# Channel normalisation split across three engines, with reordered loads on the sync queue

A Trainium2 kernel in raw Bass, reviewed for correctness before it was run.

## The reference

~~~python
import numpy as np
import jax
import jax.numpy as jnp
def _softmax(x, axis=-1):
    return jax.nn.softmax(x, axis=axis)
def _gelu(x):
    return jax.nn.gelu(x, approximate=True)
def _silu(x):
    return jax.nn.silu(x)
def _sigmoid(x):
    return jax.nn.sigmoid(x)
def _layernorm(x, axis=-1, eps=1e-5):
    m = jnp.mean(x, axis=axis, keepdims=True)
    v = jnp.var(x, axis=axis, keepdims=True)
    return (x - m) / jnp.sqrt(v + eps)
def _scatter_add(tgt, idx, src, axis=0):
    return tgt.at[idx].add(src)
def _segment_sum(src, seg, n):
    return jax.ops.segment_sum(src, seg, n)
kernel_name = 'mk_metaformer_d1_conv_nhwc96_1182cf'
def setup_inputs(seed: int = 0):
    np.random.seed(seed)
    _w = jnp.asarray
    def _rec_inputs():
        import jax
        import jax.numpy as jnp
        _gk = jax.random.key(seed)
        x = 0.0001108 + 1 * jax.random.normal(jax.random.fold_in(_gk, 1), (32, 112, 112, 96), jnp.float32)
        return x
    x = _rec_inputs()
    def _L0_conv_setup():
        import jax, jax.numpy as jnp
        import numpy as np
        CH = 96
        key = jax.random.key(seed)
        x = jax.random.normal(key, (32, 112, 112, CH), dtype=jnp.float32)
        base = jnp.array([[1.0, 0.0, -1.0], [0.0, 1.0, 0.0], [-1.0, 0.0, 1.0]], dtype=jnp.float32)
        kernel = jnp.tile(base[:, :, None, None], (1, 1, 1, CH))
        return {'x': x, 'kernel': kernel}
    _L0_conv_all = _L0_conv_setup()
    _L0_conv_in = {k: v for k, v in _L0_conv_all.items() if k in ('kernel', )}
    del _L0_conv_all
    def _L0_ffn_setup():
        import jax, jax.numpy as jnp
        import numpy as np
        def _float_quantize(x, exp_bits, man_bits):
            bias = 2 ** (exp_bits - 1) - 1
            _, e = jnp.frexp(x)
            e = e - 1
            e = jnp.maximum(e, 1 - bias)
            scale = jnp.exp2((e - man_bits).astype(x.dtype))
            q = jnp.round(x / scale) * scale
            max_val = jnp.asarray((2.0 - 2.0 ** (-man_bits)) * 2.0 ** bias, x.dtype)
            q = jnp.where(jnp.abs(q) > max_val, jnp.sign(q) * jnp.inf, q)
            return jnp.where(x == 0, jnp.zeros_like(x), q)
        EXP_MUL, MAN_MUL = (5, 2)
        EXP_ACC, MAN_ACC = (5, 10)
        q_mul = lambda x: _float_quantize(x, EXP_MUL, MAN_MUL)
        q_acc = lambda x: _float_quantize(x, EXP_ACC, MAN_ACC)
        def _qlinear(x, W, b):
            y = q_acc(jnp.einsum('bsk,nk->bsn', q_mul(x), q_mul(W)))
            return q_acc(y + q_mul(b))
        key = jax.random.key(seed)
        ks = jax.random.split(key, 5)
        n_embd, hidden = (96, 4 * 96)
        B, S = (16, 4096)
        s_in = 1.0 / np.sqrt(n_embd)
        s_h = 1.0 / np.sqrt(hidden)
        return {'x': jax.random.normal(ks[0], (B, S, n_embd), jnp.float32), 'W1': jax.random.normal(ks[1], (hidden, n_embd), jnp.float32) * s_in, 'b1': jax.random.normal(ks[2], (hidden,), jnp.float32) * s_in, 'W2': jax.random.normal(ks[3], (n_embd, hidden), jnp.float32) * s_h, 'b2': jax.random.normal(ks[4], (n_embd,), jnp.float32) * s_h}
    _L0_ffn_all = _L0_ffn_setup()
    _L0_ffn_in = {k: v for k, v in _L0_ffn_all.items() if k in ('W1', 'b1', 'W2', 'b2', )}
    del _L0_ffn_all
    return {
        "x": x,
        "L0_conv_kernel": _L0_conv_in["kernel"],
        "L0_ffn_W1": _L0_ffn_in["W1"],
        "L0_ffn_b1": _L0_ffn_in["b1"],
        "L0_ffn_W2": _L0_ffn_in["W2"],
        "L0_ffn_b2": _L0_ffn_in["b2"],
    }
def reference(x, L0_conv_kernel, L0_ffn_W1, L0_ffn_b1, L0_ffn_W2, L0_ffn_b2):
    import jax
    import jax.numpy as jnp
    def _L0_conv_ref(x, kernel):
        import jax, jax.numpy as jnp
        import numpy as np
        CH = 96
        y = jax.lax.conv_general_dilated(x, kernel, window_strides=(1, 1), padding='SAME', dimension_numbers=('NHWC', 'HWIO', 'NHWC'), feature_group_count=CH)
        return y + x
    def _L0_ffn_ref(x, W1, b1, W2, b2):
        import jax, jax.numpy as jnp
        import numpy as np
        def _float_quantize(x, exp_bits, man_bits):
            bias = 2 ** (exp_bits - 1) - 1
            _, e = jnp.frexp(x)
            e = e - 1
            e = jnp.maximum(e, 1 - bias)
            scale = jnp.exp2((e - man_bits).astype(x.dtype))
            q = jnp.round(x / scale) * scale
            max_val = jnp.asarray((2.0 - 2.0 ** (-man_bits)) * 2.0 ** bias, x.dtype)
            q = jnp.where(jnp.abs(q) > max_val, jnp.sign(q) * jnp.inf, q)
            return jnp.where(x == 0, jnp.zeros_like(x), q)
        EXP_MUL, MAN_MUL = (5, 2)
        EXP_ACC, MAN_ACC = (5, 10)
        q_mul = lambda x: _float_quantize(x, EXP_MUL, MAN_MUL)
        q_acc = lambda x: _float_quantize(x, EXP_ACC, MAN_ACC)
        def _qlinear(x, W, b):
            y = q_acc(jnp.einsum('bsk,nk->bsn', q_mul(x), q_mul(W)))
            return q_acc(y + q_mul(b))
        h = jax.nn.relu(_qlinear(x, W1, b1))
        y = _qlinear(h, W2, b2)
        return y
    def _gn(v, G=32, eps=1e-5):
        B_, H_, W_, C_ = v.shape
        g = v.reshape(B_, H_, W_, G, C_ // G)
        m = jnp.mean(g, axis=(1, 2, 4), keepdims=True)
        s = jnp.var(g, axis=(1, 2, 4), keepdims=True)
        return ((g - m) / jnp.sqrt(s + eps)).reshape(v.shape)
    def _ln_c(v, eps=1e-6):
        m = jnp.mean(v, axis=-1, keepdims=True)
        s = jnp.var(v, axis=-1, keepdims=True)
        return (v - m) / jnp.sqrt(s + eps)
    def _ln_t(v, eps=1e-5):
        m = jnp.mean(v, axis=-1, keepdims=True)
        s = jnp.var(v, axis=-1, keepdims=True)
        return (v - m) / jnp.sqrt(s + eps)
    def _to_tokens(v):
        B_, H_, W_, C_ = v.shape
        return v.reshape(B_, H_ * W_, C_)
    def _from_tokens(t, like):
        return t.reshape(like.shape)
    x = x + _L0_conv_ref(_ln_c(x), L0_conv_kernel)
    t = _to_tokens(x)
    t = t + _L0_ffn_ref(_ln_t(t), L0_ffn_W1, L0_ffn_b1, L0_ffn_W2, L0_ffn_b2)
    x = _from_tokens(t, x)
    return x
_drawn_inputs = setup_inputs
def setup_inputs(seed=0):
    import zlib
    import numpy as np
    out = dict(_drawn_inputs(seed))
    spreads = {}
    factors = {'L0_ffn_b2': 4.08}
    for name, (base, spread) in spreads.items():
        noise = np.random.default_rng([zlib.crc32(name.encode()), seed]).standard_normal(out[name].shape)
        drawn = base * np.exp(spread * noise) if base else spread * noise
        out[name] = jnp.asarray(drawn.astype(out[name].dtype))
    for name, factor in factors.items():
        out[name] = (out[name] * factor).astype(out[name].dtype)
    return out
~~~

## The kernel before

This version passed the check below.

~~~python
from contextlib import ExitStack
import concourse.bass as bass
from concourse import mybir
F32 = mybir.dt.float32
F16 = mybir.dt.float16
BF16 = mybir.dt.bfloat16
F8 = mybir.dt.float8e5
I16 = mybir.dt.int16
U16 = mybir.dt.uint16
ALU = mybir.AluOpType
ACT = mybir.ActivationFunctionType
DY = 3
DX = 3
PAIR = 2
CG = 1
TAPS = PAIR * DX
IMGS = 2
CW = 8
HALF = CW // 2
BAND_RING = 3
NORM_RING = 2
FFN_RING = 7
ACT_COLS = 6
EPS_C = 1e-6
EPS_T = 1e-5
ROUND8 = 2.0 ** 31
def metaformer(nc, x, conv_kernel, w1, b1, w2, b2, bands, out):
    B, H, W, C = x.shape
    HID = w1.shape[0]
    P = 128
    J = HID // P
    CHUNKS = W // CW
    UNIT = IMGS * CHUNKS
    GROUPS = C // PAIR
    NB = C * DX
    TOK = CW * H
    assert W % CW == 0 and C % PAIR == 0 and HID % P == 0 and HALF * H <= 512 and PAIR * IMGS * W <= 512
    assert B % IMGS == 0 and 2 * GROUPS % BAND_RING == 0
    assert 2 * UNIT % NORM_RING == 0 and 2 * UNIT % FFN_RING == 0
    with ExitStack() as ctx:
        def sb(name, shape, dt):
            return ctx.enter_context(nc.sbuf_tensor(name, shape, dt))
        def ps(name, shape, dt=F32):
            return ctx.enter_context(nc.psum_tensor(name, shape, dt))
        def sem(name):
            return ctx.enter_context(nc.semaphore(name))
        images = sb("images", [H, 2, IMGS, C, W], F32)
        xf = sb("xf", [P, FFN_RING, CW, C], F32)
        xn = sb("xn", [H, NORM_RING, CW, C], F32)
        band_ring = sb("band_ring", [H, BAND_RING, TAPS, H], F32)
        hid = sb("hid", [P, 2, J * TOK + P - H], F16)
        xt = sb("xt", [P, 2, TOK // 2], U16)
        xq = sb("xq", [H, 2, HALF, P], BF16)
        y = sb("y", [H, 2, CW, C], F16)
        w1t = sb("w1t", [C, HID], F16)
        w2t = sb("w2t", [P, J, C], F16)
        b1q = sb("b1q", [P, J], F32)
        b2q = sb("b2q", [H, C], F16)
        ident = sb("ident", [P, P], BF16)
        stats = sb("stats", [H, 2, 2, CW, 3], F32)
        std = sb("std", [H, 2, 2, CW], F32)
        rstd = sb("rstd", [H, 2, CW], F32)
        neg_mean = sb("neg_mean", [H, 2, CW], F32)
        eps = sb("eps", [H, 2], F32)
        conv_ps = ps("conv_ps", [P, 2, 512])
        hid_ps = ps("hid_ps", [P, 2, 2, 512])
        xt_ps = ps("xt_ps", [P, 1024], BF16)
        y_ps = ps("y_ps", [P, 512])
        rstd_t = xt_ps[0:H, 512:512 + 2 * CW].bitcast(F32)
        xq_8 = xq[:, :, :, :].bitcast(F8).rearrange("p b v (c o) -> p b v c o", o=2)
        xt_8 = xt[:, :, :].bitcast(F8).rearrange("p b (v h o) -> p b v o h", v=HALF, o=2)
        STAGED_FROM = UNIT
        QUARTERS = 4
        QGROUPS = GROUPS // QUARTERS
        QB = NB // QUARTERS
        band_stage = images[:, 1, :, :, :].rearrange("p i c w -> p (i c w)")[:, 0:2 * QB * H] \
            .rearrange("p (s g n h) -> p s g n h", s=2, g=QGROUPS, h=H)
        xf_flat = xf[:, :, :, :].rearrange("p r w c -> p (r w c)")
        free = [0]
        def staged(parts, n):
            a = xf_flat[0:parts, free[0]:free[0] + n]
            free[0] += n
            assert free[0] <= FFN_RING * CW * C
            return a
        ones = staged(H, 2 * H)
        PARTS = 3
        part_rows = [slice(32 * k, 32 * k + DY) for k in range(PARTS)]
        KP = 32 * (PARTS - 1) + DY
        shift = staged(KP, H).bitcast(BF16)
        is_centre = staged(KP, 1)
        taps_in = staged(KP, NB)
        taps = staged(KP, NB)
        part = staged(KP, NB).bitcast(BF16)[:, 0:NB]
        taps_16 = staged(KP, NB).bitcast(BF16)[:, 0:NB]
        w1f = staged(P, J * C).rearrange("p (j c) -> p j c", j=J)
        w2f = staged(C, HID)
        w_16 = staged(P, HID).bitcast(BF16)[:, 0:HID]
        w_8 = staged(P, HID).bitcast(F8)[:, 0:HID]
        b1_in = staged(P, J)
        b1_8 = staged(P, J).bitcast(F8)[:, 0:J]
        b2_in = staged(H, C)
        b2_8 = staged(H, C).bitcast(F8)[:, 0:C]
        SETUP_COLS = 4
        SETUPS = H // SETUP_COLS
        STEP_SETUPS = 5
        band_ps = [bank[0:H, 0:SETUP_COLS * QB] for bank in
                   (conv_ps[:, 0], conv_ps[:, 1], y_ps, *(hid_ps[:, k, u] for k in range(2) for u in range(2)))]
        BANKS = len(band_ps)
        w1_in, w2_in, small_in, taps_sem = sem("w1_in"), sem("w2_in"), sem("small_in"), sem("taps_in")
        consts = sem("consts")
        prep = sem("prep")
        w_mm, w_copied = sem("w_mm"), sem("w_copied")
        band_mm = sem("band_mm")
        band_col = [sem("band_col_dve"), sem("band_col_act")]
        bands_out = [sem(f"bands_out{i}") for i in range(QUARTERS)]
        xn_in = [sem(f"xn_in{i}") for i in range(NORM_RING)]
        xf_in = [sem(f"xf_in{i}") for i in range(FFN_RING)]
        x_out = [sem(f"x_out{i}") for i in range(FFN_RING)]
        band_in = [sem(f"band_in{i}") for i in range(BAND_RING)]
        conv_mm, conv_saved, with_conv = sem("conv_mm"), sem("conv_saved"), sem("with_conv")
        stats_t_done, std_t_done, rstd_t_done = sem("stats_t_done"), sem("std_t_done"), sem("rstd_t_done")
        stats_c_done, std_c_done, rstd_c_done = sem("stats_c_done"), sem("std_c_done"), sem("rstd_c_done")
        neg_done = sem("neg_done")
        normed = [sem("normed_act"), sem("normed_dve")]
        xq_done, xt_mm, xt_copied = sem("xq_done"), sem("xt_mm"), sem("xt_copied")
        hid_mm, hid_cast, hid_biased, hid_quant = sem("hid_mm"), sem("hid_cast"), sem("hid_biased"), sem("hid_quant")
        y_mm, y_cast, y_biased, summed = sem("y_mm"), sem("y_cast"), sem("y_biased"), sem("summed")
        LOOP = 2 * UNIT
        CONV_AT = -UNIT - 1
        NORM_AT = -LOOP - 2
        LOOP_AT = 5
        TOTAL = B * CHUNKS
        LAST = max(0, (TOTAL - LOOP - 4 - LOOP_AT) // LOOP)
        END = TOTAL + 3
        def ffn_in(t):
            return 0 <= t < TOTAL
        def norm_in(t):
            return 0 <= t + LOOP < TOTAL
        def conv_channels(t):
            m, k = divmod(t - CONV_AT, UNIT)
            return range(C * k // UNIT, C * (k + 1) // UNIT) if 0 <= m < B // IMGS else range(0)
        def saved_in(t, lo, hi):
            return [ch // PAIR for ch in conv_channels(t)[lo:hi] if ch % PAIR == PAIR - 1]
        def wait(eng, s, n):
            if not (isinstance(n, int) and n <= 0):
                eng.wait_ge(s, n)
        def chunk_at(e):
            k = e % CHUNKS
            return (e // UNIT) % 2, e // CHUNKS % IMGS, slice(CW * k, CW * k + CW)
        def dma_count(r, e, ring, per=LOOP):
            return (per // ring) * 16 * r + 16 * (e // ring + 1)
        def setups(c, t):
            n = STEP_SETUPS * (t - NORM_AT)
            return range(n, min(n + STEP_SETUPS, QUARTERS * SETUPS)) if c == t and n >= 0 else range(0)
        def run(eng, step):
            for c in range(NORM_AT - 1, LOOP_AT):
                step(0, c, c)
            if LAST:
                with eng.Fori(0, LAST) as r:
                    for c in range(LOOP_AT, LOOP_AT + LOOP):
                        step(r, c, c)
            for c in range(LOOP_AT, END - LOOP * LAST):
                step(LAST, c, LOOP * LAST + c)
        with nc.Block() as block:
            @block.gpsimd
            def _(pool):
                for i, v in enumerate((EPS_T, EPS_C)):
                    op = pool.memset(eps[:, i:i + 1], v)
                op.then_inc(consts, 1)
                pool.memset(ones, 1.0).then_inc(consts, 1)
                pool.memset(ident[:, :], 1.0).then_inc(consts, 1)
                pool.memset(shift, 0.0).then_inc(consts, 1)
                pool.memset(taps_16, 0.0).then_inc(consts, 1)
                pool.wait_ge(consts, 5)
                for k, rows in enumerate(part_rows):
                    if k:
                        pool.wait_ge(consts, 5 + 2 * k)
                    pool.affine_select(out=shift[rows, :], in_=ones[rows, :], pattern=[[1, 2 * H]],
                                       compare_op=ALU.is_equal, fill=0.0, base=-(H - 2),
                                       channel_multiplier=-1).then_inc(consts, 1)
                    pool.affine_select(out=is_centre[rows, :], in_=ones[rows, 0:1], pattern=[[1, 1]],
                                       compare_op=ALU.is_equal, fill=0.0, base=1,
                                       channel_multiplier=-1).then_inc(consts, 1)
                pool.wait_ge(consts, 11)
                pool.affine_select(out=ident[:, :], in_=ident[:, :], pattern=[[1, P]], compare_op=ALU.is_equal,
                                   fill=0.0, base=0, channel_multiplier=-1).then_inc(consts, 1)
                pool.memset(xq[:, :, :, C:P], 0.0).then_inc(consts, 1)
                pool.memset(hid[:, :, J * TOK:], 0.0).then_inc(consts, 1)
                def add_conv(r, e):
                    b, i, cols = chunk_at(e)
                    if e % UNIT == 0:
                        wait(pool, conv_saved, GROUPS * (2 * r + e // UNIT + 1))
                    pool.wait_ge(xf_in[e % FFN_RING], dma_count(r, e, FFN_RING))
                    x2 = xf[0:H, e % FFN_RING]
                    pool.tensor_tensor(x2, x2, images[:, b, i, :, cols].rearrange("p c w -> p w c"), ALU.add).then_inc(with_conv, 1)
                def add_ffn(r, e):
                    wait(pool, y_biased, LOOP * r + e + 1)
                    res = xf[0:H, e % FFN_RING]
                    pool.tensor_tensor(res, res, y[:, e % 2], ALU.add).then_inc(summed, CW)
                def step(r, c, t):
                    if ffn_in(t - 3):
                        add_ffn(r, c - 3)
                    if ffn_in(t + 2):
                        add_conv(r, c + 2)
                run(pool, step)
            @block.sync
            def _(sp):
                for rows in part_rows:
                    sp.dma_start(taps_in[rows, :].rearrange("p (d c) -> p d c", d=DX),
                                 conv_kernel.rearrange("y x i c -> y x (i c)")).then_inc(taps_sem, 16)
                sp.dma_start(w1f, w1.rearrange("(j p) c -> p j c", p=P)).then_inc(w1_in, 16)
                with nc.allow_non_contiguous_dma(reason="384 biases, once"):
                    sp.dma_start(b1_in[:, :], b1.rearrange("(j p) -> p j", p=P)).then_inc(small_in, 16)
                sp.dma_start(b2_in, b2.rearrange("(a c) -> a c", a=1).broadcast_to([H, C])).then_inc(small_in, 16)
                sp.dma_start(w2f, w2).then_inc(w2_in, 16)
                def chunk_of(dram, r, e):
                    n, cols = e // CHUNKS, chunk_at(e)[2]
                    if isinstance(r, int):
                        return dram[2 * IMGS * r + n, :, cols, :]
                    return dram[bass.ds(2 * IMGS * r + n, 1), :, cols, :].rearrange("b h w c -> (b h) w c")
                def load_xf(r, e):
                    sp.dma_start(xf[0:H, e % FFN_RING], chunk_of(x, r, e)).then_inc(xf_in[e % FFN_RING], 16)
                def store(r, e):
                    wait(sp, summed, CW * (LOOP * r + e + 1))
                    sp.dma_start(chunk_of(out, r, e), xf[0:H, e % FFN_RING]).then_inc(x_out[e % FFN_RING], 16)
                def load_xn(r, n):
                    for s in normed:
                        wait(sp, s, LOOP * r + n - NORM_RING + 1)
                    sp.dma_start(xn[:, n % NORM_RING], chunk_of(x, r, n)).then_inc(xn_in[n % NORM_RING], 16)
                def load_bands(r, c, t):
                    for ch in conv_channels(t):
                        if ch % PAIR == 0:
                            n = GROUPS * ((c - CONV_AT) // UNIT) + ch // PAIR
                            wait(sp, conv_mm, 2 * GROUPS * r + n - BAND_RING + 1)
                            sp.dma_start(band_ring[:, n % BAND_RING], bands[ch // PAIR]) \
                                .then_inc(band_in[n % BAND_RING], 16)
                def step(r, c, t):
                    if ffn_in(t + 3):
                        wait(sp, x_out[(c + 3) % FFN_RING], dma_count(r, c + 3 - FFN_RING, FFN_RING))
                    if ffn_in(t - 3):
                        store(r, c - 3)
                    if ffn_in(t + 3):
                        load_xf(r, c + 3)
                    if norm_in(t + 3):
                        load_xn(r, c + 3 + LOOP)
                    if t + 2 == CONV_AT:
                        for s in bands_out:
                            sp.wait_ge(s, 16)
                    load_bands(r, c + 2, t + 2)
                run(sp, step)
                for i in range(FFN_RING):
                    sp.wait_ge(x_out[i], dma_count(0, TOTAL - 1 - (TOTAL - 1 - i) % FFN_RING, FFN_RING))
            @block.tensor
            def _(pe):
                pe.wait_ge(consts, 14)
                pe.wait_ge(prep, 2)
                for j in range(J):
                    mm = pe.matmul(hid_ps[0:C, 0, 0, P * j:P * j + P], w_16[:, C * j:C * j + C], ident[:, :],
                                   start=True, stop=True)
                mm.then_inc(w_mm, 1)
                pe.wait_ge(prep, 4)
                for j in range(J):
                    mm = pe.matmul(hid_ps[:, 1, 0, C * j:C * j + C], w_16[0:C, P * j:P * j + P], ident[0:C, 0:C],
                                   start=True, stop=True)
                mm.then_inc(w_mm, 1)
                pe.wait_ge(prep, 31)
                pe.wait_ge(w_copied, 2)
                def build(n):
                    q, i = divmod(n, SETUPS)
                    if n >= BANKS:
                        pe.wait_ge(band_col[(n - BANKS) % 2], (n - BANKS) // 2 + 1)
                    for a in range(SETUP_COLS):
                        h = SETUP_COLS * i + a
                        mm = pe.matmul(band_ps[n % BANKS][:, QB * a:QB * (a + 1)], shift[:, H - 1 - h:2 * H - 1 - h],
                                       taps_16[:, QB * q:QB * (q + 1)], start=True, stop=True)
                    mm.then_inc(band_mm, 1)
                def to_channels(r, e):
                    wait(pe, xq_done, LOOP * r + e + 1)
                    wait(pe, xt_copied, LOOP * r + e)
                    for v in range(HALF):
                        mm = pe.matmul(xt_ps[:, H * v:H * v + H], xq[:, e % 2, v, :], ident[0:H, 0:H],
                                       start=True, stop=True, is_transpose=True)
                    mm.then_inc(xt_mm, 1)
                def ffn1_may_start(r, e):
                    wait(pe, xt_copied, LOOP * r + e + 1)
                    wait(pe, hid_cast, J * (LOOP * r + e))
                def ffn1_may_end(r, e):
                    wait(pe, hid_cast, J * (LOOP * r + e) + J - 2)
                def ffn1(r, e, j):
                    k = (J * e + j) % 2
                    for u in range(2):
                        mm = pe.matmul(hid_ps[:, k, u, 0:HALF * H], w1t[:, P * j:P * j + P],
                                       xt_8[0:C, e % 2, HALF // 2 * u:HALF // 2 * (u + 1)], start=True, stop=True)
                    mm.then_inc(hid_mm, 1)
                def ffn2(r, e, u, at_last=None):
                    n = 2 * (LOOP * r + e) + u
                    if u == 0:
                        wait(pe, hid_quant, LOOP * r + e + 1)
                    wait(pe, y_cast, n)
                    for w in range(HALF):
                        tok = (HALF * u + w) * H
                        for j in range(J):
                            if w == HALF - 1 and j == J - 1 and at_last:
                                at_last()
                            mm = pe.matmul(y_ps[:, C * w:C * w + C], hid[:, e % 2, TOK * j + tok:TOK * j + tok + P],
                                           w2t[:, j, :], start=(j == 0), stop=(j == J - 1))
                    mm.then_inc(y_mm, 1)
                def conv(r, c, t, ch, at_last=None):
                    m = (c - CONV_AT) // UNIT
                    g, i = divmod(ch, PAIR)
                    n = GROUPS * m + g
                    if i == 0:
                        if g == 0:
                            if t == CONV_AT:
                                for s in band_col:
                                    pe.wait_ge(s, QUARTERS * SETUPS // 2)
                            for s in normed:
                                wait(pe, s, LOOP * r + UNIT * (m + 1))
                        wait(pe, conv_saved, 2 * GROUPS * r + n - 1)
                        pe.wait_ge(band_in[n % BAND_RING], dma_count(r, n, BAND_RING, 2 * GROUPS))
                    dst = conv_ps[0:H, n % 2, IMGS * W * i:IMGS * W * (i + 1)].rearrange("p (m w) -> p m w", m=IMGS)
                    for dx in (1, 0, 2):
                        if dx == 2 and at_last:
                            at_last()
                        lo, hi = max(0, 1 - dx), min(W, W + 1 - dx)
                        mm = pe.matmul(dst[:, :, lo:hi], band_ring[:, n % BAND_RING, PAIR * dx + i, :],
                                       images[:, m % 2, :, ch, lo + dx - 1:hi + dx - 1], start=(dx == 1),
                                       stop=(dx == 2), skip_group_check=True)
                    if i == PAIR - 1:
                        mm.then_inc(conv_mm, 1)
                def convs(r, c, t, lo, hi, at_last=None):
                    chans = conv_channels(t)[lo:hi]
                    for ch in chans:
                        conv(r, c, t, ch, at_last if ch == chans[-1] else None)
                    if at_last and not len(chans):
                        at_last()
                def step(r, c, t):
                    for n in setups(c, t):
                        build(n)
                    if ffn_in(t - 1):
                        to_channels(r, c - 1)
                    convs(r, c, t, 1, 3, (lambda: ffn1_may_start(r, c - 1)) if ffn_in(t - 1) else None)
                    if ffn_in(t - 1):
                        ffn1(r, c - 1, 0)
                    convs(r, c, t, 3, C)
                    if ffn_in(t - 2):
                        ffn2(r, c - 2, 0, (lambda: ffn1_may_end(r, c - 1)) if ffn_in(t - 1) else None)
                    elif ffn_in(t - 1):
                        ffn1_may_end(r, c - 1)
                    if ffn_in(t - 1):
                        ffn1(r, c - 1, 1)
                        ffn1(r, c - 1, 2)
                    convs(r, c + 1, t + 1, 0, 1)
                    if ffn_in(t - 2):
                        ffn2(r, c - 2, 1)
                run(pe, step)
            @block.scalar
            def _(act):
                act.wait_ge(w_mm, 1)
                nc.scalar.activation(w1t[:, :], hid_ps[0:C, 0, 0, 0:HID], ACT.Identity).then_inc(w_copied, 1)
                act.wait_ge(w_mm, 2)
                nc.scalar.activation(w2t[:, :, :], hid_ps[:, 1, 0, 0:J * C].rearrange("p (j c) -> p j c", j=J),
                                     ACT.Identity).then_inc(w_copied, 1)
                def build(n):
                    q, i = divmod(n, SETUPS)
                    act.wait_ge(band_mm, n + 1)
                    if q >= 2 and i == 1:
                        act.wait_ge(bands_out[q - 2], 16)
                    nc.scalar.activation(band_stage[:, q % 2, :, :, SETUP_COLS * i:SETUP_COLS * (i + 1)],
                                         band_ps[n % BANKS].rearrange("p (h g n) -> p g n h", h=SETUP_COLS, n=TAPS),
                                         ACT.Identity).then_inc(band_col[1], 1)
                def send(q):
                    for s in band_col:
                        act.wait_ge(s, SETUPS // 2 * (q + 1))
                    act.dma_start(bands[QGROUPS * q:QGROUPS * (q + 1)].rearrange("g h n k -> h g n k"),
                                  band_stage[:, q % 2]).then_inc(bands_out[q], 16)
                def copy_xt(r, e):
                    wait(act, xt_mm, LOOP * r + e + 1)
                    nc.scalar.activation(xt[:, e % 2], xt_ps[:, 0:TOK // 2].bitcast(U16),
                                         ACT.Identity).then_inc(xt_copied, 1)
                def cast_hid(r, e, j):
                    k = (J * e + j) % 2
                    wait(act, hid_mm, J * (LOOP * r + e) + j + 1)
                    if j == 0:
                        wait(act, y_mm, 2 * (LOOP * r + e) - 2)
                    nc.scalar.activation(hid[:, e % 2, TOK * j:TOK * (j + 1)].rearrange("p (u n) -> p u n", u=2),
                                         hid_ps[:, k, :, 0:HALF * H], ACT.Identity).then_inc(hid_cast, 1)
                def cast_y(r, e, u):
                    n = 2 * (LOOP * r + e) + u
                    wait(act, y_mm, n + 1)
                    if u == 0:
                        wait(act, summed, CW * (LOOP * r + e - 1))
                    nc.scalar.activation(y[:, e % 2, HALF * u:HALF * u + HALF, :],
                                         y_ps[0:H, 0:HALF * C].rearrange("p (w c) -> p w c", c=C),
                                         ACT.Identity).then_inc(y_cast, 1)
                def normalise(r, n, lo, hi):
                    b, i, cols = chunk_at(n)
                    if lo == 0:
                        wait(act, neg_done, LOOP * r + n + 1)
                        wait(act, with_conv, LOOP * r + n - LOOP + 1)
                        if n == STAGED_FROM:
                            for s in bands_out:
                                act.wait_ge(s, 16)
                    for w in range(lo, hi):
                        op = nc.scalar.activation(images[:, b, i, :, cols.start + w], xn[:, n % NORM_RING, w, :],
                                                  ACT.Identity, bias=neg_mean[:, n % 2, w:w + 1],
                                                  scale=rstd[:, n % 2, w:w + 1])
                    if hi == ACT_COLS:
                        op.then_inc(normed[0], 1)
                def save_conv(r, c, t, lo, hi):
                    m = (c - CONV_AT) // UNIT
                    for g in saved_in(t, lo, hi):
                        n = GROUPS * m + g
                        wait(act, conv_mm, 2 * GROUPS * r + n + 1)
                        nc.scalar.activation(
                            images[:, m % 2, :, PAIR * g:PAIR * (g + 1), :].rearrange("p i c w -> p c i w"),
                            conv_ps[0:H, n % 2, 0:PAIR * IMGS * W].rearrange("p (c i w) -> p c i w", c=PAIR,
                                                                             i=IMGS),
                            ACT.Identity).then_inc(conv_saved, 1)
                def root_t(r, e):
                    wait(act, stats_t_done, LOOP * r + e + 1)
                    nc.scalar.activation(std[:, e % 2, 0, :], stats[:, e % 2, 0, :, 2], ACT.Sqrt,
                                         bias=eps[:, 0:1], scale=1.0 / C).then_inc(std_t_done, 1)
                def root_c(r, n):
                    wait(act, stats_c_done, LOOP * r + n + 1)
                    nc.scalar.activation(std[:, n % 2, 1, :], stats[:, n % 2, 1, :, 2], ACT.Sqrt,
                                         bias=eps[:, 1:2], scale=1.0 / C).then_inc(std_c_done, 1)
                def step(r, c, t):
                    for n in setups(c, t):
                        if n % 2:
                            build(n)
                        if n % SETUPS == SETUPS - 1:
                            send(n // SETUPS)
                    if ffn_in(t - 3):
                        cast_y(r, c - 3, 1)
                    if ffn_in(t - 1):
                        copy_xt(r, c - 1)
                    if norm_in(t + 1):
                        normalise(r, c + 1 + LOOP, 0, ACT_COLS // 2)
                    save_conv(r, c, t, 0, 1)
                    if norm_in(t + 1):
                        normalise(r, c + 1 + LOOP, ACT_COLS // 2, ACT_COLS)
                    if ffn_in(t - 1):
                        cast_hid(r, c - 1, 0)
                    save_conv(r, c, t, 1, 2)
                    save_conv(r, c, t, 3, C)
                    if ffn_in(t + 1):
                        root_t(r, c + 1)
                    save_conv(r, c, t, 2, 3)
                    if ffn_in(t - 2):
                        cast_y(r, c - 2, 0)
                    if norm_in(t + 2):
                        root_c(r, c + 2 + LOOP)
                    if ffn_in(t - 1):
                        cast_hid(r, c - 1, 1)
                        cast_hid(r, c - 1, 2)
                run(act, step)
            @block.vector
            def _(dve):
                dve.wait_ge(w1_in, 16)
                dve.tensor_copy(w_8[:, 0:J * C], w1f.rearrange("p j c -> p (j c)"),
                                saturate=False).then_inc(prep, 1)
                dve.wait_ge(prep, 1)
                dve.tensor_copy(w_16[:, 0:J * C], w_8[:, 0:J * C]).then_inc(prep, 1)
                dve.wait_ge(w_mm, 1)
                dve.wait_ge(w2_in, 16)
                dve.tensor_copy(w_8[0:C, :], w2f, saturate=False).then_inc(prep, 1)
                dve.wait_ge(prep, 3)
                dve.tensor_copy(w_16[0:C, :], w_8[0:C, :]).then_inc(prep, 1)
                dve.wait_ge(taps_sem, 16 * PARTS)
                dve.wait_ge(consts, 14)
                for rows in part_rows:
                    tv = taps[rows, :].rearrange("p (g d i) -> p d g i", d=DX, i=PAIR)
                    ti = taps_in[rows, :].rearrange("p (d g i) -> p d g i", d=DX, i=PAIR)
                    lo = GROUPS // 2
                    for d in range(DX):
                        for half in range(2):
                            gs = slice(lo * half, lo * (half + 1))
                            if d == 1:
                                op = dve.tensor_scalar(tv[:, d, gs], ti[:, d, gs], is_centre[rows, :], None, ALU.add)
                            else:
                                op = dve.tensor_copy(tv[:, d, gs], ti[:, d, gs])
                            op.then_inc(prep, 1)
                steps = 4 + 2 * DX * PARTS
                for k in range(PARTS):
                    dve.wait_ge(prep, steps)
                    for rows in part_rows[k:]:
                        dst = taps_16 if rows is part_rows[k] else part
                        dve.tensor_copy(dst[rows, :], taps[rows, :]).then_inc(prep, 1)
                        steps += 1
                    dve.wait_ge(prep, steps)
                    for rows in part_rows[k + 1:]:
                        dve.tensor_tensor(taps[rows, :], taps[rows, :], part[rows, :], ALU.subtract).then_inc(prep, 1)
                        steps += 1
                dve.wait_ge(small_in, 32)
                dve.tensor_copy(b1_8[:, :], b1_in[:, :], saturate=False).then_inc(prep, 1)
                dve.tensor_copy(b2_8, b2_in, saturate=False).then_inc(prep, 1)
                dve.wait_ge(prep, 33)
                dve.tensor_copy(b1q[:, :], b1_8[:, :]).then_inc(prep, 1)
                dve.tensor_copy(b2q[:, :], b2_8).then_inc(prep, 1)
                def build(n):
                    q, i = divmod(n, SETUPS)
                    dve.wait_ge(band_mm, n + 1)
                    if q >= 2 and i == 0:
                        dve.wait_ge(bands_out[q - 2], 16)
                    dve.tensor_copy(band_stage[:, q % 2, :, :, SETUP_COLS * i:SETUP_COLS * (i + 1)],
                                    band_ps[n % BANKS].rearrange("p (h g n) -> p g n h", h=SETUP_COLS, n=TAPS)) \
                        .then_inc(band_col[0], 1)
                def add_bias(r, e, j):
                    wait(dve, hid_cast, J * (LOOP * r + e) + j + 1)
                    part_j = hid[:, e % 2, TOK * j:TOK * (j + 1)]
                    dve.tensor_scalar(part_j, part_j, b1q[:, j:j + 1], None, ALU.add).then_inc(hid_biased, 1)
                def quantise(r, e):
                    wait(dve, hid_biased, J * (LOOP * r + e) + J)
                    bits = hid[:, e % 2, 0:J * TOK]
                    dve.tensor_scalar(bits.bitcast(U16), bits.bitcast(I16), ROUND8, -ROUND8, ALU.add,
                                      ALU.add).then_inc(hid_quant, 1)
                def moments(i, e, src):
                    for w in range(0, CW, 2):
                        op = dve.bn_stats(stats[:, e % 2, i, w:w + 2, :].rearrange("p w s -> p (w s)"),
                                          src[:, w:w + 2, :].rearrange("p w c -> p c w"))
                    return op
                def statistics_t(r, e):
                    wait(dve, with_conv, LOOP * r + e + 1)
                    wait(dve, xq_done, LOOP * r + e - 1)
                    moments(0, e, xf[0:H, e % FFN_RING]).then_inc(stats_t_done, 1)
                def statistics_c(r, n):
                    for s in normed:
                        wait(dve, s, LOOP * r + n - 1)
                    dve.wait_ge(xn_in[n % NORM_RING], dma_count(r, n, NORM_RING))
                    moments(1, n, xn[:, n % NORM_RING]).then_inc(stats_c_done, 1)
                def add_y_bias(r, e):
                    wait(dve, y_cast, 2 * (LOOP * r + e) + 2)
                    dve.tensor_tensor(y[:, e % 2], y[:, e % 2], b2q[:, :].unsqueeze(1).broadcast_to([H, CW, C]),
                                      ALU.add).then_inc(y_biased, 1)
                def invert_t(r, e):
                    wait(dve, xt_copied, LOOP * r + e)
                    wait(dve, std_t_done, LOOP * r + e + 1)
                    dve.reciprocal(rstd_t, std[:, e % 2, 0]).then_inc(rstd_t_done, 1)
                def invert_c(r, n):
                    wait(dve, std_c_done, LOOP * r + n + 1)
                    dve.reciprocal(rstd[:, n % 2], std[:, n % 2, 1]).then_inc(rstd_c_done, 1)
                def negate_mean(r, n):
                    wait(dve, rstd_c_done, LOOP * r + n + 1)
                    dve.scalar_tensor_tensor(out=neg_mean[:, n % 2, :], in0=stats[:, n % 2, 1, :, 1], scalar=-1.0,
                                             in1=rstd[:, n % 2], op0=ALU.mult, op1=ALU.mult).then_inc(neg_done, 1)
                def scale(r, e):
                    for w in range(CW):
                        op = dve.scalar_tensor_tensor(
                            out=xq_8[:, e % 2, w // 2, 0:C, w % 2], in0=xf[0:H, e % FFN_RING, w, :],
                            scalar=stats[:, e % 2, 0, w, 1:2], in1=rstd_t[:, w:w + 1].broadcast_to([H, C]),
                            op0=ALU.subtract, op1=ALU.mult, saturate=False)
                    op.then_inc(xq_done, 1)
                def normalise(r, n):
                    b, i, cols = chunk_at(n)
                    wait(dve, with_conv, LOOP * r + n - LOOP + 1)
                    if n == STAGED_FROM:
                        for s in bands_out:
                            dve.wait_ge(s, 16)
                    for w in range(ACT_COLS, CW):
                        op = dve.tensor_scalar(images[:, b, i, :, cols.start + w], xn[:, n % NORM_RING, w, :],
                                               stats[:, n % 2, 1, w, 1:2], rstd[:, n % 2, w:w + 1],
                                               ALU.subtract, ALU.mult)
                    op.then_inc(normed[1], 1)
                def step(r, c, t):
                    if norm_in(t + 1):
                        invert_c(r, c + 1 + LOOP)
                    if ffn_in(t - 2):
                        add_bias(r, c - 2, 0)
                    if norm_in(t + 1):
                        negate_mean(r, c + 1 + LOOP)
                        normalise(r, c + 1 + LOOP)
                    if ffn_in(t - 2):
                        add_bias(r, c - 2, 1)
                        add_bias(r, c - 2, 2)
                    if ffn_in(t - 3):
                        add_y_bias(r, c - 3)
                    if ffn_in(t - 2):
                        quantise(r, c - 2)
                    if ffn_in(t):
                        invert_t(r, c)
                    if ffn_in(t + 1):
                        statistics_t(r, c + 1)
                    if ffn_in(t):
                        wait(dve, rstd_t_done, LOOP * r + c + 1)
                    if norm_in(t + 2):
                        statistics_c(r, c + 2 + LOOP)
                    for n in setups(c, t):
                        if n % 2 == 0:
                            build(n)
                    if ffn_in(t):
                        scale(r, c)
                run(dve, step)
_INS = ["x", "L0_conv_kernel", "L0_ffn_W1", "L0_ffn_b1", "L0_ffn_W2", "L0_ffn_b2"]
def kernel(**inputs):
    import numpy as np
    import concourse.bacc as bacc
    from concourse.bass_utils import run_bass_kernel_spmd
    nc = bacc.Bacc("TRN2", target_bir_lowering=False, num_devices=1,
                   dynamic_dma_scratch_size=1024)
    arrays, args = {}, []
    for name in _INS:
        a = np.ascontiguousarray(inputs[name])
        arrays[f"in_{name}"] = a
        args.append(nc.dram_tensor(f"in_{name}", a.shape, mybir.dt.from_np(a.dtype), kind="ExternalInput").ap())
    H, C = inputs["x"].shape[1], inputs["x"].shape[3]
    bands = nc.dram_tensor("bands", (C // CG // 2, H, TAPS * CG, H), F32, kind="Internal").ap()
    out = nc.dram_tensor("out", inputs["x"].shape, F32, kind="ExternalOutput").ap()
    metaformer(nc, *args, bands, out)
    r = run_bass_kernel_spmd(nc, [arrays], core_ids=[0])
    return r.results[0]["out"]
~~~

## The change

The change takes one of the eight normalised columns per chunk off VectorE and gives it to GpSimd, so that ScalarE handles columns 0 to 5, VectorE column 6 and GpSimd column 7. A third semaphore, `normed_pool`, joins the `normed` list, so every existing consumer waits for GpSimd's share as well. GpSimd waits for the reciprocal deviation and for its own earlier residual add before it overwrites a column. The sync queue now issues the next `xn` load at the head of its step, ahead of the store and the `xf` load.

~~~diff
--- before.py
+++ after.py
@@ -20,8 +20,9 @@
 BAND_RING = 3
 NORM_RING = 2
 FFN_RING = 7
 ACT_COLS = 6
+DVE_COLS = 1
 EPS_C = 1e-6
 EPS_T = 1e-5
 ROUND8 = 2.0 ** 31
 def metaformer(nc, x, conv_kernel, w1, b1, w2, b2, bands, out):
@@ -120,9 +121,9 @@
         conv_mm, conv_saved, with_conv = sem("conv_mm"), sem("conv_saved"), sem("with_conv")
         stats_t_done, std_t_done, rstd_t_done = sem("stats_t_done"), sem("std_t_done"), sem("rstd_t_done")
         stats_c_done, std_c_done, rstd_c_done = sem("stats_c_done"), sem("std_c_done"), sem("rstd_c_done")
         neg_done = sem("neg_done")
-        normed = [sem("normed_act"), sem("normed_dve")]
+        normed = [sem("normed_act"), sem("normed_dve"), sem("normed_pool")]
         xq_done, xt_mm, xt_copied = sem("xq_done"), sem("xt_mm"), sem("xt_copied")
         hid_mm, hid_cast, hid_biased, hid_quant = sem("hid_mm"), sem("hid_cast"), sem("hid_biased"), sem("hid_quant")
         y_mm, y_cast, y_biased, summed = sem("y_mm"), sem("y_cast"), sem("y_biased"), sem("summed")
         LOOP = 2 * UNIT
@@ -196,13 +197,30 @@
                 def add_ffn(r, e):
                     wait(pool, y_biased, LOOP * r + e + 1)
                     res = xf[0:H, e % FFN_RING]
                     pool.tensor_tensor(res, res, y[:, e % 2], ALU.add).then_inc(summed, CW)
+                def normalise(r, n):
+                    b, i, cols = chunk_at(n)
+                    if n < LOOP:
+                        pool.wait_ge(rstd_c_done, n + 1)
+                    if n == STAGED_FROM:
+                        for s in bands_out:
+                            pool.wait_ge(s, 16)
+                    for w in range(ACT_COLS + DVE_COLS, CW):
+                        op = pool.tensor_scalar(images[:, b, i, :, cols.start + w], xn[:, n % NORM_RING, w, :],
+                                                stats[:, n % 2, 1, w, 1:2], rstd[:, n % 2, w:w + 1],
+                                                ALU.subtract, ALU.mult)
+                    op.then_inc(normed[2], 1)
                 def step(r, c, t):
                     if ffn_in(t - 3):
                         add_ffn(r, c - 3)
+                    if norm_in(t + 1) and c + 1 >= 0:
+                        wait(pool, rstd_c_done, LOOP * r + c + 2 + LOOP)
+                        wait(pool, with_conv, LOOP * r + c + 2)
                     if ffn_in(t + 2):
                         add_conv(r, c + 2)
+                    if norm_in(t + 1):
+                        normalise(r, c + 1 + LOOP)
                 run(pool, step)
             @block.sync
             def _(sp):
                 for rows in part_rows:
@@ -234,16 +252,16 @@
                             wait(sp, conv_mm, 2 * GROUPS * r + n - BAND_RING + 1)
                             sp.dma_start(band_ring[:, n % BAND_RING], bands[ch // PAIR]) \
                                 .then_inc(band_in[n % BAND_RING], 16)
                 def step(r, c, t):
+                    if norm_in(t + 3):
+                        load_xn(r, c + 3 + LOOP)
                     if ffn_in(t + 3):
                         wait(sp, x_out[(c + 3) % FFN_RING], dma_count(r, c + 3 - FFN_RING, FFN_RING))
                     if ffn_in(t - 3):
                         store(r, c - 3)
                     if ffn_in(t + 3):
                         load_xf(r, c + 3)
-                    if norm_in(t + 3):
-                        load_xn(r, c + 3 + LOOP)
                     if t + 2 == CONV_AT:
                         for s in bands_out:
                             sp.wait_ge(s, 16)
                     load_bands(r, c + 2, t + 2)
@@ -556,9 +574,9 @@
                     wait(dve, with_conv, LOOP * r + n - LOOP + 1)
                     if n == STAGED_FROM:
                         for s in bands_out:
                             dve.wait_ge(s, 16)
-                    for w in range(ACT_COLS, CW):
+                    for w in range(ACT_COLS, ACT_COLS + DVE_COLS):
                         op = dve.tensor_scalar(images[:, b, i, :, cols.start + w], xn[:, n % NORM_RING, w, :],
                                                stats[:, n % 2, 1, w, 1:2], rstd[:, n % 2, w:w + 1],
                                                ALU.subtract, ALU.mult)
                     op.then_inc(normed[1], 1)
~~~

## The check

The check is the build for the chip, then a run in the instruction-level simulator with its race detector on. The run must end, and the outputs must be finite and agree with the reference within bounds. The ways it can end:

A. it passes
B. a data race: two accesses to the same memory (SBUF, PSUM or DRAM) that nothing orders, a PSUM bank conflict among them
C. a semaphore race: a wait that different increments can meet, or an increment or clear that is not ordered with a wait and can change what the wait sees
D. deadlock or hang: instructions wait on each other for ever, whether the build finds the cycle, the simulator stops, or the run times out
E. NaN or inf turns up in an output or on the way
F. wrong values: finite, but they differ from the reference by more than the check allows
G. a read of memory that was never written or still holds another tile's data, or an access out of bounds
H. the build refuses the kernel: no space, an operand or instruction that the hardware rules do not allow, or a check of the builder such as low-precision accumulation
I. the chip stops the program with an error

## The review, before the run

The sizes are CHUNKS = 14, UNIT = 28, LOOP = 56, TOTAL = 448 and LAST = 6. Normalisation of chunk n runs in step c = n − 57.

**RAW into GpSimd's new op.** It reads `xn`, `stats` and `rstd`.
- For c + 1 >= 0 it waits `rstd_c_done` at `LOOP * r + c + 2 + LOOP`, which is n + 1 for n = c + 1 + LOOP. For n < LOOP it waits n + 1 inside `normalise`. The two cases cover every n.
- `rstd_c_done` follows `std_c_done`, which follows `stats_c_done`. VectorE waited `xn_in` before that, so the DMA's bytes are ordered transitively, as they already are for ScalarE.

**WAR on the inputs.**
- `load_xn` and `statistics_c` both loop over `normed`, so both gain the third semaphore. Each needs n − 1 increments, meaning chunks up to n − 2 are finished, and n − 2 is the last user of the two-slot ring.
- `invert_c(n)` overwrites `rstd` with no `normed` wait of its own. It follows `statistics_c(n)` on the same engine, which holds that wait.

**The images buffer.**
- GpSimd writes the columns that `add_conv(n - LOOP)` read. It waits `with_conv` at c + 2 = n − LOOP + 1, so consecutive GpSimd instructions are not trusted to order themselves.
- Earlier PE reads and ScalarE saves precede that add through `conv_saved`.
- For n = 28 the `STAGED_FROM` wait on all of `bands_out` protects `band_stage`, which occupies half 1.
- PE waits for every `normed` semaphore at UNIT·(m+1) before unit m, and `save_conv` follows through `conv_mm`.
- The convolution unit running in step c has parity opposite to the half being normalised.
- `add_conv(c + 2)` may still be running, but it reads different columns. ScalarE and VectorE already had that overlap.

**Counts.** `range(7, 8)` and `range(6, 7)` each give one op, so each semaphore gains exactly one per chunk, 448 in all. All eight columns are written. `normed[2]` has a single producer and is never cleared.

**Deadlock, the least trusted place.** In step c = 28m − 30 GpSimd runs `add_conv(28(m-1))`, which waits for GROUPS·m saves, and only then normalises chunk 28m + 27. In that same step PE waits for that chunk before starting unit m.
- PE issues channels 93 to 95 of unit m − 1 in `convs(..., 1, 3)` and `convs(..., 3, C)`, ahead of that wait.
- ScalarE saves groups 46 and 47 in `save_conv(1, 2)` and `save_conv(3, C)`. Before those it needs `to_channels(c - 1)` and `ffn1(c - 1, 0)` from this PE step, VectorE's `neg_done`, and `with_conv` from GpSimd's previous step.
- GpSimd's other waits are `y_biased` for c − 3, `rstd_c_done` from the head of VectorE's step, `with_conv` from its own add one step earlier, and `xf_in` for c + 2 from sync step c − 1. None needs PE past its wait.
- At m = 1 (c = −2) the numbers are 48 saves, chunk 55 and a PE wait of 56. They close the same way.

**Sync reorder.**
- `load_xn(c + 3 + LOOP)` waits for GpSimd's step-c normalise. That follows `add_conv(c + 2)`, whose `xf` load was issued in sync step c − 1.
- The `xf` load that now comes later is first needed in GpSimd step c + 1. Bands loaded here are first needed near the end of PE step c + 1.
- Only the sync queue waits on `x_out`.
- The first `xf` load (t = −3) still follows the `bands_out` wait at t = −31, which guards the staging area in `xf`.

**Operands and numerics.** Everything is in SBUF, so the PSUM page's ban on GpSimd access is respected. Both pointer scalars are F32 of shape [112, 1]. Subtract then multiply is the formula VectorE used. No tensor grew, and one semaphore more leaves about 60 in use.

**Loop forms.** The tests on `n` and `c` are on Python integers. In GpSimd's new code only wait values contain `r`. Inside the Fori c >= 5, so the waits placed before `add_conv` are always emitted. In the tail, `norm_in` stops at chunk 447 on every engine.

The remaining doubt is whether the builder accepts `pool.tensor_scalar` with two pointer scalars. Nothing in the rules shown forbids it.

Chances: A 91%, B 3%, C 1%, D 2%, E 0.5%, F 0.5%, G 0.5%, H 1%, I 0.5%.

Forecast: A.

## The result

The version passed the check. It also gave the right result on a Trainium2 chip.

## An earlier try

An earlier version of this change failed with a data race:

~~~text
RaceCondition: Single-core race (core 0)
WRITE(images) without proper synchronization with prior op READ(images) which is Pool instruction #76, but this WRITE is only synchronized with Pool instructions through #75.
Prior Instruction I-187 :  PL TensorTensor wait:S[xf_in0]>=16 out=[dt.float32@xf_set:[[5376, 112], [1, 768]]] in=[dt.float32@xf_set:[[5376, 112], [1, 768]], dt.float32@images_set:[[43008, 112], [1, 8], [112, 96]]] op=AluOpType.add  update:S[with_conv]++1
Current Instruction I-193 :  PL TensorScalarPtr wait:S[rstd_c_done]>=57 out=[dt.float32@images_set+7:[[43008, 112], [112, 96]]] in=[dt.float32@xn_set+672:[[1536, 112], [1, 96]], dt.float32@stats_set+46:[[96, 112], [1, 1]], dt.float32@rstd_set+7:[[16, 112], [1, 1]]] op0=AluOpType.subtract reverse0=False op1=AluOpType.mult reverse1=False apply_transpose=False is_tensor_scalar_addr=False is_scalar_tensor_tensor=False is_tensor_tensor_scan=False negate_second_output=False  update:S[normed_pool]++1
~~~

From that version to this one:

~~~diff
--- before.py
+++ after.py
@@ -200,7 +200,8 @@
                     pool.tensor_tensor(res, res, y[:, e % 2], ALU.add).then_inc(summed, CW)
                 def normalise(r, n):
                     b, i, cols = chunk_at(n)
-                    wait(pool, rstd_c_done, LOOP * r + n + 1)
+                    if n < LOOP:
+                        pool.wait_ge(rstd_c_done, n + 1)
                     if n == STAGED_FROM:
                         for s in bands_out:
                             pool.wait_ge(s, 16)
@@ -212,6 +213,9 @@
                 def step(r, c, t):
                     if ffn_in(t - 3):
                         add_ffn(r, c - 3)
+                    if norm_in(t + 1) and c + 1 >= 0:
+                        wait(pool, rstd_c_done, LOOP * r + c + 2 + LOOP)
+                        wait(pool, with_conv, LOOP * r + c + 2)
                     if ffn_in(t + 2):
                         add_conv(r, c + 2)
                     if norm_in(t + 1):
@@ -249,14 +253,14 @@
                             sp.dma_start(band_ring[:, n % BAND_RING], bands[ch // PAIR]) \
                                 .then_inc(band_in[n % BAND_RING], 16)
                 def step(r, c, t):
+                    if norm_in(t + 3):
+                        load_xn(r, c + 3 + LOOP)
                     if ffn_in(t + 3):
                         wait(sp, x_out[(c + 3) % FFN_RING], dma_count(r, c + 3 - FFN_RING, FFN_RING))
                     if ffn_in(t - 3):
                         store(r, c - 3)
                     if ffn_in(t + 3):
                         load_xf(r, c + 3)
-                    if norm_in(t + 3):
-                        load_xn(r, c + 3 + LOOP)
                     if t + 2 == CONV_AT:
                         for s in bands_out:
                             sp.wait_ge(s, 16)
~~~

## Which parts matter

Each of these was run through the same check:

- the change without its part at lines 124 to 124 (from `normed = [sem("normed_act"), sem("normed_dve")]`) of the kernel before: was refused by the build ("IndexError: list index out of range /   line 223, in _: run(pool, step) /   line 158, in run: step(0, c, c)")
- the change without its part at lines 203 to 205 (from `if ffn_in(t + 2):`) of the kernel before: deadlocked ("DeadlockException: Deadlock detected! / simulate(): machine quiescent with 52 timeline(s) still parked — deadlock: /   core 0 I-14692: parked on SemWait { wait: SyncWait { sync_type: semaphore, id: 140, ant_name: Some("stats_c_done"), wait_mode: sem_ge_imm, wait_value: Some(3), wait_reg: None }, receive_overhead_ns: 8 }")

## Why

**The column that GpSimd both reads and overwrites.** `add_conv(r, e)` reads all eight columns of chunk e from `images`. `normalise(r, n)` on the same engine later writes column 7 of chunk n = e + LOOP into the same bytes. The earlier try had only the `rstd_c_done` wait in front of that write, and it failed there.

The message fits n = 56 at c = −1. The wait `rstd_c_done >= 57` is n + 1, and `images_set+7` is column 7 of half 0, image 0. The prior read waits `xf_in0 >= 16`, which is `add_conv` for chunk 0, issued at c = −2.

The `rstd_c_done` wait falls just short of that read. `statistics_c(56)` waits `normed` up to 55, so VectorE has seen GpSimd through `normalise(54)`, which stands immediately before `add_conv(0)` in GpSimd's code. `statistics_t(0)`, which waits for `with_conv` 1, stands after `invert_c(56)` in VectorE's step. This agrees with "synchronized with Pool instructions through #75" when the read is #76.

This version adds `wait(pool, with_conv, LOOP * r + c + 2)`. At c = −1 it asks for 1, which is exactly `add_conv(0)`. One less would have asked for nothing there and left the race. The awaited add was issued one GpSimd step earlier, so the wait on its own engine's semaphore cannot block itself.

**ScalarE and PE on the same bytes.** The awaited add sits behind `wait(pool, conv_saved, GROUPS * (2 * r + e // UNIT + 1))`, taken at the start of its unit. Every save of that unit, and through `conv_mm` every matmul read, is therefore over. For chunk 28, `if n == STAGED_FROM:` waits for all four `bands_out`, because half 1 held `band_stage`.

**Inputs used again.** `load_xn`, `statistics_c` and PE's `conv` all loop over `normed`, so the third semaphore reaches them without an edit. The first two wait for n − 1 increments, which frees slot n % 2 after chunk n − 2. Had `load_xn` and `statistics_c` named the two old semaphores singly, GpSimd's reads of `xn`, `stats` and `rstd` would have been unprotected; in `conv`, PE would have had no wait for GpSimd's write of the unit's last column.

**Counts.** `range(6, 7)` and `range(7, 8)` each give one instruction, and one increment follows per chunk.

The run without the part at lines 203 to 205 deadlocked. Removing waits alone cannot cause that, so GpSimd's `normalise` call must have been missing. VectorE's `statistics_c(2)`, at c = −56, then waits for `normed[2]` to reach 1. That increment would come from GpSimd's `normalise(0)` at c = −57. ScalarE's `root_c(2)` waits for `stats_c_done` 3 from that same `statistics_c(2)`, which matches the parked instruction printed. The run shows that the call is needed; it tests neither of the added waits.

The run without line 124 shows only that `normed[2]` must exist.

**Not settled.** Three things changed after the earlier try: the `with_conv` wait, the earlier place of the `rstd_c_done` wait, and `load_xn` moved to the head of the sync step. The message points at the first. The `rstd_c_done` number is unchanged, since n + 1 equals c + 2 + LOOP. By the code, the old sync order gives no cycle either: the `xn` load of sync step c waits for GpSimd's step-c `normalise`, and the `xn`, `xf` and band loads which that needs were issued in earlier sync steps. The last two look like matters of timing. Each change alone was not run.

## On a chip

This version gave the right result on a Trainium2 chip, so what stays open is the earlier try, for which no chip run is shown. The Trainium skill's page "GPSIMD Engine Reference" describes stale reads when one Q7 core reads partitions that another core wrote in the preceding Pool instruction; here the read and the write cover the same 112 partitions, so nothing shown says whether silicon would have failed without the wait.

## The review in hindsight

The forecast was right. The deciding step was the `images` paragraph: "It waits `with_conv` at c + 2 = n − LOOP + 1, so consecutive GpSimd instructions are not trusted to order themselves." The earlier try confirms that this was the pair of accesses that needed ordering, and that `rstd_c_done` alone did not provide it.

The review named the unit-boundary deadlock as its least trusted place and closed it by numbers: 48 saves, chunk 55 and a PE wait of 56 at c = −2. Those numbers hold.

Its remaining doubt, whether `pool.tensor_scalar` with two pointer scalars would be accepted, is settled by the earlier try's message, which shows that instruction running on the Pool engine. No real flaw is visible in the review.

## What to carry to other kernels

When a second kind of work moves onto GpSimd, list the bytes that engine already reads or writes and check that a wait or an explicit drain orders each reuse; the race detector here did not accept program order on GpSimd. Count what an existing wait really implies: `rstd_c_done` covered GpSimd's work only up to the instruction before the read that mattered. When a semaphore joins a list, check that every consumer loops over the list and that the new producer increments once per trip, because the run with its part left out parked the machine within the first chunks.
